# A change to a kernel

A Trainium2 kernel in Tile for eight cores. Each change is traced through the code before it is run; then its result is given, and at the end why.

## The inputs

From the reference program:

~~~python
kernel_name = 'mk_seq_preln_d1_jaxref_r8_db6601'
~~~

The reference program's inputs, by name, type and shape, before any split over the cores:

~~~text
L0_attn_resid: bfloat16 [4, 512, 512]
L0_attn_Wq: bfloat16 [512, 512]
L0_attn_Wk: bfloat16 [512, 128]
L0_attn_Wv: bfloat16 [512, 128]
L0_attn_Wo: bfloat16 [512, 512]
L0_ffn_W_gate: bfloat16 [1376, 512]
L0_ffn_W_up: bfloat16 [1376, 512]
L0_ffn_W_down: bfloat16 [512, 1376]
~~~

## The kernel

This version passes the check below.

~~~python
import math
import ml_dtypes
import numpy as np
import concourse.bass as bass
from concourse import mybir
ACT = mybir.ActivationFunctionType
ALU = mybir.AluOpType
AX = mybir.AxisListType
BF = mybir.dt.bfloat16
F32 = mybir.dt.float32
NEG = -1.0e30
GROUPS = [list(range(8))]
FT = [128] * 10 + [96]
T_COS, T_SIN, T_CQ, T_MN = 0, 256, 512, 768
T_W = 896
SAFE = 1.0e30
C_ID, C_S, C_RM, C_K1, C_COS, C_SIN = 0, 128, 640, 644, 645, 1157
C_A, C_W = 645, 1669
def input_shard_spec():
    every = ("core_a", "core_b", "hbm")
    return {
        "L0_attn_resid": (("core_a", "core_b"), None, None),
        "L0_ffn_W_gate": (every, None),
        "L0_ffn_W_up": (every, None),
        "L0_ffn_W_down": (every, None),
    }
def _rope_tables(pos):
    theta, factor, hi, lo, l0 = 500000.0, 32.0, 4.0, 1.0, 1024
    f32 = np.float32
    idx = np.arange(0, 16, 2, dtype=f32) / f32(16)
    freq = (f32(1.0 / (2.0 * math.pi)) * np.power(f32(theta), -idx)).astype(f32)
    scaled = np.where(freq < f32(lo / l0), freq / f32(factor), freq)
    smooth = np.clip((f32(l0) * freq - f32(lo)) / f32(hi - lo), 0.0, 1.0).astype(f32)
    fsm = (1.0 - smooth) * (freq / f32(factor)) + smooth * freq
    mid = (freq >= f32(lo / l0)) & (freq <= f32(hi / l0))
    freq = np.where(mid, fsm, scaled).astype(f32)
    phase = (f32(2.0 * math.pi) * pos.astype(f32)[:, None] * freq[None, :]).astype(f32)
    emb = np.concatenate([phase, phase], axis=-1)
    return np.cos(emb), np.sin(emb)
def _shift(pos):
    return np.where(pos == 0, 0.0, np.where(pos < 16, 15.0, np.where(pos < 64, 35.0, 50.0)))
def _tables():
    t = np.zeros((2, 128, T_W), np.float32)
    m = np.zeros((2, 128, 256), np.float32)
    for h in range(2):
        i = np.arange(256)
        pos = 128 * (i // 64) + 64 * h + i % 64
        cos, sin = _rope_tables(pos)
        t[h, :, T_COS : T_COS + 256] = np.tile(cos.T, (8, 1))
        t[h, :, T_SIN : T_SIN + 256] = np.tile(sin.T, (8, 1))
        t[h, 16::32, T_CQ : T_CQ + 256] = -4.0 * _shift(pos)
        p, q = np.arange(128)[:, None], np.arange(128)[None, :] % 64
        m[h] = np.where(np.arange(256)[None, :] <= pos[0:128, None], 0.0, NEG)
        t[h, :, T_MN : T_MN + 128] = np.where(p <= 64 * h + q, 3.0e38, 0.0)
    c = np.zeros((128, C_W), np.float32)
    c[:, C_ID : C_ID + 128] = np.eye(128)
    rot = np.zeros((128, 128), np.float32)
    for g in range(8):
        for d in range(8):
            rot[16 * g + d + 8, 16 * g + d] = -1.0
            rot[16 * g + d, 16 * g + d + 8] = 1.0
    for s in range(2):
        sel = np.zeros((128, 128), np.float32)
        for g in range(s, 8, 2):
            for d in range(16):
                sel[16 * g + d, 32 * (g // 2) + d] = 1.0
        c[:, C_S + 256 * s : C_S + 256 * s + 128] = sel
        c[:, C_S + 256 * s + 128 : C_S + 256 * s + 256] = rot @ sel
    for gi in range(4):
        c[32 * gi : 32 * gi + 32, C_RM + gi] = 1.0
    c[16::32, C_K1] = 1.0
    cos, sin = _rope_tables(np.arange(512))
    c[:, C_COS : C_COS + 512] = np.tile(cos.T, (8, 1))
    c[:, C_SIN : C_SIN + 512] = np.tile(sin.T, (8, 1))
    return tuple(a.astype(ml_dtypes.bfloat16) for a in (t, c, m))
def kernel(tc, ins, outs):
    nc = tc.nc
    x = ins["L0_attn_resid"]
    wq, wk, wv, wo = (ins["L0_attn_W" + n] for n in "qkvo")
    wg, wu, wd = (ins["L0_ffn_W_" + n] for n in ("gate", "up", "down"))
    out = outs[0]
    tab_np, con_np, msk_np = _tables()
    tab_d = nc.inline_tensor(tab_np, name="rope_and_masks")
    con_d = nc.inline_tensor(con_np, name="constants")
    msk_d = nc.inline_tensor(msk_np, name="causal_mask")
    with (
        tc.sbuf_pool(name="sb", bufs=1) as sb,
        tc.sbuf_pool(name="wk2", bufs=2) as w2,
        tc.sbuf_pool(name="wk4", bufs=4) as w4,
        tc.sbuf_pool(name="wp", bufs=6) as wp,
        tc.psum_pool(name="psc", bufs=1) as psc,
        tc.psum_pool(name="ps2", bufs=2) as ps2,
        tc.psum_pool(name="psm", bufs=3) as psm,
    ):
        xt = sb.tile([128, 4, 512], BF, name="xt")
        con = sb.tile([128, C_W], BF, name="con")
        wq_s = sb.tile([128, 4, 512], BF, name="wq_s")
        wk_s = sb.tile([128, 4, 128], BF, name="wk_s")
        wv_s = sb.tile([128, 4, 128], BF, name="wv_s")
        wo_s = sb.tile([128, 4, 512], BF, name="wo_s")
        wgn = sb.tile([128, 2, 2, 512], BF, name="wgn")
        wdn = sb.tile([64, 1376], BF, name="wdn")
        tab = sb.tile([128, T_W], BF, name="tab")
        xo = sb.tile([128, 2, 512], BF, name="xo")
        nhalf = sb.tile([128, 4], F32, name="nhalf")
        nc.gpsimd.memset(nhalf[:], -0.5)
        warm = sb.tile([128, 512], BF, name="warm")
        nc.vector.memset(warm[:], 0.0)
        nc.sync.dma_start(out=xt[:, 0, :], in_=x[0, 0:128, :])
        nc.scalar.dma_start(out=xt[:, 1, :], in_=x[0, 128:256, :])
        nc.sync.dma_start(out=wk_s[:], in_=wk.rearrange("(p k) n -> p k n", p=128))
        nc.sync.dma_start(out=con[:, 0:C_A], in_=con_d[:, 0:C_A])
        nc.scalar.dma_start(out=wq_s[:], in_=wq.rearrange("(p k) n -> p k n", p=128))
        nc.scalar.dma_start(out=con[:, C_A:], in_=con_d[:, C_A:])
        nc.sync.dma_start(out=xt[:, 2:4, :], in_=x[0, 256:512, :].rearrange("(j p) d -> p j d", p=128))
        nc.scalar.dma_start(out=wgn[:, 0, 0, :], in_=wg[0:128, :])
        nc.scalar.dma_start(out=wgn[0:44, 0, 1, :], in_=wg[128:172, :])
        h = nc.sync.snap(nc.sync.partition_id() % 2)
        nc.sync.dma_start(out=tab[:], in_=tab_d[bass.ds(h, 1)].rearrange("o p w -> (o p) w"))
        nc.sync.dma_start(out=wgn[:, 1, 0, :], in_=wu[0:128, :])
        nc.sync.dma_start(out=wgn[0:44, 1, 1, :], in_=wu[128:172, :])
        nc.sync.dma_start(out=wdn[:], in_=wd[:, :])
        nc.sync.dma_start(out=wv_s[:], in_=wv.rearrange("(p k) n -> p k n", p=128))
        for jj in range(2):
            nc.sync.dma_start(
                out=xo[64 * jj : 64 * jj + 64, :, :],
                in_=x.rearrange("o (t jj two p) d -> two jj p (o t) d", two=2, p=64, jj=2)[bass.ds(h, 1), jj].rearrange(
                    "o p t d -> (o p) t d"
                ),
            )
        nc.sync.dma_start(out=wo_s[:], in_=wo.rearrange("(k p) n -> p k n", p=128))
        msk = sb.tile([128, 256], BF, name="msk")
        nc.sync.dma_start(out=msk[:], in_=msk_d[bass.ds(h, 1)].rearrange("o p w -> (o p) w"))
        ident = con[:, C_ID : C_ID + 128]
        def warmup(n):
            pw = psc.tile([128, 512], F32, name="cx")
            for _ in range(n):
                nc.tensor.matmul(pw[:], lhsT=warm[:, 0:128], rhs=warm[:], start=True, stop=True)
        vaug = sb.tile([128, 4, 8, 17], BF, name="vaug")
        nc.gpsimd.memset(vaug[:], 1.0)
        mine = sb.tile([128, 2080], BF, name="mine")
        nc.gpsimd.memset(mine[96:128, 2016:2080], 0.0)
        wall = sb.tile([128, 8, 2080], BF, name="wall")
        left = sb.tile([128, 2, 4, 8, 44], BF, name="left")
        pd, pl = [], []
        for i in range(4):
            if i < 2:
                t_ = sb.tile([128, 2, 4, 128], BF, name=f"pl{i}")
                nc.vector.memset(t_[:, :, :, 0:64], 0.0)
                pl.append(t_)
            t_ = sb.tile([128, 4, 256], BF, name=f"pd{i}")
            nc.vector.memset(t_[:, :, 0:64], 0.0)
            pd.append(t_)
        rmask = sb.tile([128, 5], F32, name="rmask")
        class Norm:
            def __init__(self, srcs, dsts):
                self.srcs, self.dsts, self.n = srcs, dsts, len(srcs)
                self.st = w4.tile([128, 2, 6], F32, name="st")
                self.mv = w4.tile([128, 2, 2], F32, name="mv")
                self.rs = w4.tile([128, 2], F32, name="rs")
            def stats(self, i):
                nc.vector.bn_stats(out=self.st[:, i, :], in_=self.srcs[i])
                nc.vector.bn_aggr(out=self.mv[:, i, :], in_=self.st[:, i, :])
            def power(self):
                n = self.n
                nc.vector.tensor_scalar(
                    out=self.rs[:, 0:n], in0=self.mv[:, 0:n, 1], scalar1=1e-5, scalar2=None, op0=ALU.add
                )
                nc.gpsimd.tensor_tensor(out=self.rs[:, 0:n], in0=self.rs[:, 0:n], in1=nhalf[:, 0:n], op=ALU.pow)
            def apply(self, pool=0):
                for i in reversed(range(self.n)):
                    (nc.gpsimd if i < pool else nc.vector).tensor_scalar(
                        out=self.dsts[i],
                        in0=self.srcs[i],
                        scalar1=self.mv[:, i, 0:1],
                        scalar2=self.rs[:, i : i + 1],
                        op0=ALU.subtract,
                        op1=ALU.mult,
                    )
        xT = sb.tile([128, 4, 4, 128], BF, name="xT")
        qa = sb.tile([128, 2, 2, 4, 128], BF, name="qa")
        kz = sb.tile([128, 4, 2, 256], BF, name="kz")
        kps = [sb.tile([128, 2, 256], BF, name=f"kp{t}") for t in range(2)]
        wq_v = sb.tile([128, 4, 4, 128], BF, name="wq_v")
        class Half:
            def __init__(self, t):
                self.t = t
                self.xn = w2.tile([128, 2, 512], BF, name="xn")
                self.ln = Norm([xt[:, 2 * t, :], xt[:, 2 * t + 1, :]], [self.xn[:, 0, :], self.xn[:, 1, :]])
            def transpose(self, i, copy):
                pt = psm.tile([128, 4, 128], BF, name="mm")
                for k in range(4):
                    nc.tensor.transpose(pt[:, k, :], self.xn[:, i, :].rearrange("p (c k) -> p k c", k=4)[:, k], ident)
                copy(out=xT[:, :, 2 * self.t + i, :], in_=pt[:])
            def kproj(self):
                self.pk = psm.tile([128, 256], F32, name="mm")
                for k in range(4):
                    nc.tensor.matmul(
                        self.pk[:],
                        lhsT=wk_s[:, k, :],
                        rhs=xT[:, k, 2 * self.t : 2 * self.t + 2, :].rearrange("p j q -> p (j q)"),
                        start=k == 0,
                        stop=k == 3,
                    )
            def kab(self):
                self.ab = w2.tile([128, 2, 256], BF, name="abk")
                for r, o in ((0, C_COS + 256 * self.t), (1, C_SIN + 256 * self.t)):
                    nc.vector.tensor_tensor(out=self.ab[:, r], in0=self.pk[:], in1=con[:, o : o + 256], op=ALU.mult)
            def selk(self):
                pp = psm.tile([128, 2, 256], F32, name="mm")
                for s in range(2):
                    for r in range(2):
                        o = C_S + 256 * s + 128 * r
                        nc.tensor.matmul(
                            pp[:, s, :], lhsT=con[:, o : o + 128], rhs=self.ab[:, r], start=r == 0, stop=r == 1
                        )
                nc.scalar.activation(out=kps[self.t][:], in_=pp[:], func=ACT.Identity, bias=rmask[:, 4:5], scale=1.0)
            def kzs(self, gi, eng=nc.vector):
                eng.tensor_scalar(
                    out=kz[:, gi],
                    in0=kps[0][:],
                    scalar1=rmask[:, gi : gi + 1],
                    scalar2=None,
                    op0=ALU.mult,
                )
            def qproj(self):
                self.pq = psm.tile([128, 4, 128], F32, name="mm")
                for hh in range(4):
                    for k in range(4):
                        nc.tensor.matmul(
                            self.pq[:, hh, :],
                            lhsT=wq_v[:, k, hh],
                            rhs=xT[:, k, 2 * self.t : 2 * self.t + 2, bass.ds(hq, 64)],
                            start=k == 0,
                            stop=k == 3,
                        )
                self.qraw = w2.tile([128, 4, 128], BF, name="qraw")
                nc.scalar.copy(out=self.qraw[:], in_=self.pq[:])
            def qab_(self, eng=nc.vector):
                self.qab = w2.tile([128, 2, 4, 128], BF, name="abq")
                for r, o in ((0, T_COS + 128 * self.t), (1, T_SIN + 128 * self.t)):
                    eng.tensor_tensor(
                        out=self.qab[:, r],
                        in0=self.qraw[:],
                        in1=tab[:, o : o + 128].unsqueeze(1).broadcast_to([128, 4, 128]),
                        op=ALU.mult,
                    )
            def selq(self):
                self.ps = []
                for s in range(2):
                    ps = psm.tile([128, 4, 128], F32, name="mm")
                    for r in range(2):
                        o = C_S + 256 * s + 128 * r
                        nc.tensor.matmul(
                            ps.rearrange("p a q -> p (a q)"),
                            lhsT=con[:, o : o + 128],
                            rhs=self.qab[:, r].rearrange("p a q -> p (a q)"),
                            start=r == 0,
                            stop=r == 1,
                        )
                    self.ps.append(ps)
            def qas(self, s):
                o = T_CQ + 128 * self.t
                nc.vector.tensor_tensor(
                    out=qa[:, self.t, s],
                    in0=self.ps[s][:],
                    in1=tab[:, o : o + 128].unsqueeze(1).broadcast_to([128, 4, 128]),
                    op=ALU.add,
                )
            def vproj(self):
                t = self.t
                pv = psm.tile([128, 2, 128], F32, name="mm")
                for i in range(2):
                    for k in range(4):
                        nc.tensor.matmul(
                            pv[:, i, :], lhsT=xT[:, k, 2 * t + i, :], rhs=wv_s[:, k, :], start=k == 0, stop=k == 3
                        )
                return lambda: nc.scalar.copy(
                    out=vaug[:, 2 * t : 2 * t + 2].rearrange("p j g e -> p (j g) e")[:, :, 0:16],
                    in_=pv.rearrange("p j (g d) -> p (j g) d", g=8),
                )
        def weights_gu(i, copy):
            pa = ps2.tile([128, 4, 256], BF, name="sc")
            for k in range(4):
                nc.tensor.transpose(pa[:, k, 0:128], wgn[:, i, 0, 128 * k : 128 * k + 128], ident)
            for k in range(4):
                nc.tensor.transpose(pa[:, k, 128:172], wgn[0:44, i, 1, 128 * k : 128 * k + 128], ident[0:44, 0:44])
            return lambda: copy(
                out=mine[:, 688 * i : 688 * i + 688].rearrange("p (k f) -> p k f", k=4), in_=pa[:, :, 0:172]
            )
        dstd = mine[:, 1376:2080].rearrange("p (i d) -> p i d", i=11)
        wdv = wdn.rearrange("p (r f) -> p r f", r=8)
        stg = sb.tile([64, 352], BF, name="stg")
        def weights_dn():
            pa = psm.tile([128, 11, 64], BF, name="mm")
            for i in range(11):
                src = wdv[:, i, 0:128] if i < 8 else stg[:, 128 * (i - 8) : min(128 * (i - 7), 352)]
                nc.tensor.transpose(pa[0 : FT[i], i, :], src, ident[0:64, 0:64])
            def evac():
                nc.scalar.mul(out=dstd[:, 0:10, :], in_=pa[:, 0:10], mul=0.5)
                nc.scalar.mul(out=dstd[0:96, 10, :], in_=pa[0:96, 10], mul=0.5)
            return evac
        def gather():
            with tc.collective(replica_groups=GROUPS, shared_outs=[wall[:]], sems=1) as cc:
                inc = cc.remote_dma_broadcast_einops(wall[:], mine[:], remote_sem=cc.sems[0], repeat="R p f -> S p R f")
                yield
                cc.wait_inc(cc.sems[0], inc, acquire=[wall[:]])
            for w in range(2):
                nc.gpsimd.tensor_copy(
                    out=left[:, w],
                    in_=wall[:, :, 688 * w : 688 * w + 688].rearrange("p r (k f) -> p k r f", k=4)[:, :, :, 128:172],
                )
        ctxn = sb.tile([128, 2, 512], BF, name="ctxn")
        rng = sb.tile([128, 2, 4, 16], F32, name="rng")
        state = {"pd": 0}
        state.update(cx=None, raw=[], ready=[])
        def mask():
            work = state["raw"].pop(0)
            pt = work[-1]
            nc.vector.tensor_tensor(
                out=pt[:, :, 64:192],
                in0=pt[:, :, 64:192],
                in1=tab[:, T_MN : T_MN + 128].unsqueeze(1).broadcast_to([128, 4, 128]),
                op=ALU.min,
            )
            state["ready"].append(work)
        def context():
            t, s, gi, ptiles, pt = state["ready"].pop(0)
            g = 2 * gi + s
            if gi == 0:
                state["cx"] = psc.tile([128, 16, 17], F32, name="cx")
            cx = state["cx"]
            for hh in range(4):
                for kb, p in enumerate(ptiles):
                    nc.tensor.matmul(
                        cx[:, 4 * gi + hh, :],
                        lhsT=p[:, hh, :],
                        rhs=vaug[:, kb, g, :],
                        start=kb == 0,
                        stop=kb == len(ptiles) - 1,
                    )
            if gi < 3:
                return
            den, rc = rng[:, 0, 2 * t + s], rng[:, 1, 2 * t + s]
            nc.vector.tensor_scalar(out=den, in0=cx[:, :, 16], scalar1=1e-37, scalar2=None, op0=ALU.max)
            nc.vector.reciprocal(out=rc, in_=den)
            nc.vector.tensor_tensor(
                out=ctxn[:, t, :].rearrange("p (gi s e) -> p gi s e", gi=4, s=2)[:, :, s, :].rearrange(
                    "p gi (hh d) -> p gi hh d", hh=4
                ),
                in0=cx[:, :, 0:16].rearrange("p (gi hh) d -> p gi hh d", gi=4),
                in1=rc.rearrange("p (gi hh) -> p gi hh", gi=4).unsqueeze(3).broadcast_to([128, 4, 4, 16]),
                op=ALU.mult,
            )
        def flush(lag=0):
            while len(state["raw"]) > (lag > 0):
                mask()
            while len(state["raw"]) + len(state["ready"]) > lag:
                context()
        def step(s, gi):
            ptiles = []
            k0, k1 = kz[:, gi, s, 0:128], kz[:, gi, s, 128:256]
            sd = ps2.tile([128, 3, 256], F32, name="sc")
            for i, (kk, q0) in enumerate(((k1, 64), (k0, 0), (k0, 64))):
                nc.tensor.matmul(sd[:, i], lhsT=kk, rhs=qa[:, 0, s, :, q0 : q0 + 64], start=True, stop=True)
            pt = pd[state["pd"] % 4]
            state["pd"] += 1
            nc.scalar.activation(
                out=pt[:, :, 64:256].rearrange("p h (b q) -> p b h q", b=3),
                in_=sd.rearrange("p b (h q) -> p b h q", h=4),
                func=ACT.Exp,
                scale=0.25,
            )
            ptiles += [pt[:, :, 128:256], pt[:, :, 0:128]]
            state["raw"].append((0, s, gi, ptiles, pt))
            flush(2)
        def pair(s, gp):
            p = []
            for kb in range(4):
                q0 = 64 if kb == 3 else 0
                sc = ps2.tile([128, 2, 512], F32, name="sc")
                scv = sc[:, :, 0 : 4 * (128 - q0)]
                for j in range(2):
                    r = 32 * (2 * gp + j)
                    nc.tensor.matmul(
                        scv[:, j],
                        lhsT=kps[kb // 2][r : r + 32, s, 128 * (kb % 2) : 128 * (kb % 2) + 128],
                        rhs=qa[r : r + 32, 1, s, :, q0:128],
                        start=True,
                        stop=True,
                    )
                if kb == 3:
                    pt = pl[gp]
                else:
                    pt = wp.tile([128, 2, 4, 128], BF, name="p")
                nc.scalar.activation(
                    out=pt[:, :, :, q0:128],
                    in_=scv.rearrange("p j (h q) -> p j h q", h=4),
                    func=ACT.Exp,
                    scale=0.25,
                )
                p.append(pt)
                if kb >= 2:
                    v = pt[:, :, :, q0 : q0 + 64].rearrange("p j h q -> p (j h) q")
                    nc.vector.tensor_tensor(
                        out=v,
                        in0=v,
                        in1=tab[:, T_MN : T_MN + 64].unsqueeze(1).broadcast_to([128, 8, 64]),
                        op=ALU.min,
                    )
                if kb < 3:
                    yield
            for j in range(2):
                state["ready"].append((1, s, 2 * gp + j, [t_[:, j] for t_ in p], None))
            yield
        y = sb.tile([128, 2, 512], BF, name="y")
        recv = sb.tile([128, 2, 8, 512], BF, name="recv")
        def tail(t, again=False):
            ctxT = w2.tile([128, 4, 128], BF, name="ctxT")
            pt = psm.tile([128, 4, 128], BF, name="mm")
            for k in range(4):
                nc.tensor.transpose(pt[:, k, :], ctxn[:, t, 128 * k : 128 * k + 128], ident)
            nc.vector.tensor_copy(out=ctxT[:], in_=pt[:])
            yield
            po = psm.tile([128, 512], F32, name="mm")
            nc.tensor.matmul(po[:], lhsT=ident, rhs=xo[:, t, :], start=True, stop=False)
            for k in range(4):
                nc.tensor.matmul(po[:], lhsT=ctxT[:, k, :], rhs=wo_s[:, k, :], start=False, stop=k == 3)
            x1 = w2.tile([128, 512], F32, name="x1")
            x2 = w2.tile([128, 512], BF, name="x2")
            ln = Norm([po[:]], [x2[:]])
            ln.stats(0)
            ln.power()
            nc.scalar.copy(out=x1[:], in_=po[:])
            ln.apply()
            yield
            x2T = w2.tile([128, 4, 128], BF, name="x2T")
            pt = psm.tile([128, 4, 128], BF, name="mm")
            for k in range(4):
                nc.tensor.transpose(pt[:, k, :], x2[:, 128 * k : 128 * k + 128], ident)
            nc.vector.tensor_copy(out=x2T[:], in_=pt[:])
            yield
            hT = w2.tile([128, 11, 128], BF, name="hT")
            py = psm.tile([128, 512], F32, name="mm")
            def down(i0, i1):
                for i in range(i0, i1):
                    m = FT[i]
                    nc.tensor.matmul(
                        py[:],
                        lhsT=hT[0:m, i, :],
                        rhs=wall[0:m, :, 1376 + 64 * i : 1376 + 64 * i + 64],
                        start=i == 0,
                        stop=i == 10,
                    )
            groups = ((0, 2), (2, 4), (4, 6), (6, 8), (8, 10), (10, 11))
            for n_, (i0, i1) in enumerate(groups):
                m, n = FT[i0], i1 - i0
                if t or n_ >= 3:
                    pgu = ps2.tile([128, 2, 2, 128], F32, name="sc")
                else:
                    pgu = psm.tile([128, 2, 2, 128], F32, name="mm")
                th = w2.tile([128, 2, 128], BF, name="th")
                ga = w2.tile([128, 2, 128], BF, name="ga")
                for w in range(2):
                    for i in range(i0, i1):
                        for k in range(4):
                            if i < 8:
                                lt = wall[:, i, 688 * w + 172 * k : 688 * w + 172 * k + 128]
                            else:
                                lt = left[:, w, k].rearrange("p r f -> p (r f)")[:, 128 * (i - 8) : 128 * (i - 8) + FT[i]]
                            nc.tensor.matmul(
                                pgu[0:m, w, i - i0, :], lhsT=lt, rhs=x2T[:, k, :], start=k == 0, stop=k == 3
                            )
                    if w == 0:
                        nc.scalar.activation(out=th[0:m, 0:n], in_=pgu[0:m, 0, 0:n], func=ACT.Tanh, scale=0.5)
                        nc.vector.scalar_tensor_tensor(
                            out=ga[0:m, 0:n],
                            in0=th[0:m, 0:n],
                            scalar=1.0,
                            in1=pgu[0:m, 0, 0:n],
                            op0=ALU.add,
                            op1=ALU.mult,
                        )
                    else:
                        nc.vector.tensor_tensor(
                            out=hT[0:m, i0:i1, :], in0=ga[0:m, 0:n], in1=pgu[0:m, 1, 0:n], op=ALU.mult
                        )
                    yield
                if n_:
                    down(*groups[n_ - 1])
                    yield
            down(*groups[-1])
            yield
            nc.vector.tensor_tensor(out=y[:, t, :], in0=py[:], in1=x1[:], op=ALU.add)
            with tc.collective(replica_groups=GROUPS, shared_outs=[recv[:, t]], sems=1) as cc:
                inc = cc.remote_dma_broadcast_einops(
                    recv[:, t], y[:, t, :], remote_sem=cc.sems[0], repeat="R p f -> S p R f"
                )
                cc.wait_inc(cc.sems[0], inc, acquire=[recv[:, t]])
            ov = out.rearrange("b (t jj h p) d -> t jj h p b d", t=2, jj=2, h=2)
            for jj in range(2):
                for hh in range(2):
                    (nc.gpsimd if again else nc.sync).dma_start(
                        out=ov[t, jj, hh],
                        in_=recv[64 * jj : 64 * jj + 64, t].rearrange("p (b h) d -> h p b d", h=2)[hh],
                    )
        def drive(gen, n):
            for _ in range(n):
                next(gen, None)
        t0, t1 = tail(0), tail(1)
        E = mybir.EngineType
        pcopy = nc.gpsimd.tensor_copy
        h0, h1 = Half(0), Half(1)
        with tc.manual_schedule(engines={E.PE, E.DVE, E.Activation, E.Pool}):
            hq = nc.tensor.snap(64 * (nc.tensor.partition_id() % 2))
            warmup(11)
            h0.ln.stats(0)
            h0.ln.stats(1)
            h0.ln.power()
            h0.ln.apply()
            nc.vector.tensor_copy(out=rmask[:], in_=con[:, C_RM : C_RM + 5])
            for k in range(4):
                (pcopy if k % 2 else nc.scalar.copy)(
                    out=wq_v[:, k].rearrange("p hh (g e) -> p hh g e", g=8),
                    in_=wq_s[:, k, :].rearrange("p (g hh e) -> p hh g e", g=8, hh=4),
                )
            h0.transpose(0, nc.scalar.copy)
            h0.transpose(1, nc.vector.tensor_copy)
            warmup(1)
            h0.kproj()
            h0.qproj()
            h0.kab()
            pcopy(out=stg.rearrange("p (r f) -> p r f", r=8), in_=wdv[:, :, 128:172])
            h1.ln.stats(0)
            e0 = weights_gu(0, nc.scalar.copy)
            h0.selk()
            h0.qab_()
            e0()
            h1.ln.stats(1)
            h1.ln.power()
            e1 = weights_gu(1, nc.scalar.copy)
            h0.selq()
            h0.kzs(0)
            e1()
            h0.qas(0)
            dn = weights_dn()
            dn()
            step(0, 0)
            ga = gather()
            next(ga)
            h0.kzs(1)
            v0 = h0.vproj()
            v0()
            h0.kzs(2)
            h1.ln.apply(1)
            step(0, 1)
            h1.transpose(1, nc.scalar.copy)
            h0.kzs(3)
            step(0, 2)
            h0.qas(1)
            step(0, 3)
            h1.transpose(0, nc.vector.tensor_copy)
            step(1, 0)
            h1.kproj()
            step(1, 1)
            h1.kab()
            h1.qproj()
            step(1, 2)
            h1.selk()
            step(1, 3)
            h1.qab_()
            v1 = h1.vproj()
            flush()
            v1()
            h1.selq()
            h1.qas(0)
            drive(t0, 1)
            p0, p1, p2, p3 = pair(0, 0), pair(0, 1), pair(1, 0), pair(1, 1)
            drive(p0, 2)
            drive(t0, 1)
            h1.qas(1)
            drive(p0, 1)
            next(ga, None)
            drive(p0, 1)
            drive(t0, 1)
            drive(p1, 1)
            flush()
            for p_, f in ((p1, 1), (p1, 1), (p1, 1), (p2, 2), (p2, 1), (p2, 1), (p2, 1), (p3, 1), (p3, 0), (p3, 0), (p3, 0)):
                drive(t0, f)
                drive(p_, 1)
                if p_ is not p1:
                    flush()
            drive(t0, 1)
            flush()
            drive(t0, 2)
            drive(t1, 1)
            drive(t0, 1)
            drive(t1, 1)
            drive(t0, 6)
            drive(t1, 1)
        drive(t0, 99)
        okp = sb.tile([128, 129], F32, name="okp")
        ok = sb.tile([128, 16], BF, name="ok")
        oks = sb.tile([128, 8, 16], BF, name="oks")
        nc.gpsimd.memset(ok[:], 1.0)
        nc.vector.tensor_scalar(
            out=okp[:, 0:128], in0=rng.rearrange("p c a b -> p (c a b)"), scalar1=SAFE, scalar2=None, op0=ALU.is_le
        )
        nc.vector.tensor_reduce(out=ok[:, 0:1], in_=okp[:, 0:128], axis=AX.X, op=ALU.min)
        with tc.collective(replica_groups=GROUPS, shared_outs=[oks[:]], sems=1) as cc:
            inc = cc.remote_dma_broadcast_einops(oks[:], ok[:], remote_sem=cc.sems[0], repeat="R p f -> S p R f")
            cc.wait_inc(cc.sems[0], inc, acquire=[oks[:]])
        drive(t1, 4)
        nc.vector.tensor_reduce(out=okp[:, 128:129], in_=oks.rearrange("p r f -> p (r f)"), axis=AX.X, op=ALU.min)
        one = sb.tile([128, 1], F32, name="one")
        nc.vector.memset(one[:], 1.0)
        pc = psc.tile([128, 16, 17], F32, name="cx")
        nc.tensor.matmul(pc[0:1, 0, 0:1], lhsT=okp[:, 128:129], rhs=one[:], start=True, stop=True)
        flag = sb.tile([1, 1], mybir.dt.int32, name="flag")
        nc.vector.tensor_scalar(out=flag[:], in0=pc[0:1, 0, 0:1], scalar1=127.5, scalar2=None, op0=ALU.is_lt)
        drive(t1, 99)
        def true_max():
            ident32 = sb.tile([128, 128], F32, name="ident32")
            nc.vector.tensor_copy(out=ident32[:], in_=ident)
            dm = sb.tile([128, 4, 32], F32, name="dm")
            nc.vector.memset(dm[:], 0.0)
            for t in range(2):
                n = 256 * (t + 1)
                for s in range(2):
                    for hh in range(4):
                        for gi in range(4):
                            ps = psm.tile([128, 512], F32, name="mm")
                            r = slice(32 * gi, 32 * gi + 32)
                            for i in range(t + 1):
                                nc.tensor.matmul(
                                    ps[:, 256 * i : 256 * i + 256],
                                    lhsT=qa[r, t, s, hh, :],
                                    rhs=kps[i][r, s, :],
                                    start=True,
                                    stop=i < t,
                                )
                            nc.tensor.matmul(ps[:, n - 256 : n], lhsT=ident, rhs=msk[:], start=False, stop=True)
                            nc.vector.tensor_reduce(
                                out=dm[:, gi, 16:17], in_=ps[:, 0:n], axis=AX.X, op=ALU.max, negate=True
                            )
                        pt = psm.tile([128, 128], F32, name="mm")
                        nc.tensor.transpose(pt[:], dm.rearrange("p g e -> p (g e)"), ident32[:])
                        nc.vector.tensor_tensor(
                            out=qa[:, t, s, hh, :], in0=qa[:, t, s, hh, :], in1=pt[:], op=ALU.add
                        )
        bad = nc.values_load(flag[:], engines=(E.PE, E.DVE, E.Activation, E.Pool))
        with tc.If(bad != 0):
            true_max()
            for t in range(2):
                for i in range(8):
                    if t == 0:
                        step(i // 4, i % 4)
                    elif i % 2 == 0:
                        drive(pair(i // 4, i % 4 // 2), 9)
                        flush()
                flush()
                drive(tail(t, True), 99)
~~~

## The check

Each version is built for the chip and then run in the instruction-level simulator with its race detector on. The run must end, and the outputs must be finite and agree with the reference within bounds. A version can fail by a data race, a semaphore race, a deadlock, NaN or inf, wrong values, a read of memory that it has not written, or a refusal by the build. The simulator fills memory that was never written with NaN and refuses most reads of bytes that still belong to an earlier tile. Tile gives a tile its slot at its first write; tiles of one tag take their slots in the order in which the code first writes them, while other ready work may be reordered; a deadlock over slots is found when the kernel is built.

## Change 1, to the kernel above

~~~diff
--- before.py
+++ after.py
@@ -455,7 +455,7 @@
             groups = ((0, 2), (2, 4), (4, 6), (6, 8), (8, 10), (10, 11))
             for n_, (i0, i1) in enumerate(groups):
                 m, n = FT[i0], i1 - i0
-                if t or n_ >= 3:
+                if t or n_ >= 4:
                     pgu = ps2.tile([128, 2, 2, 128], F32, name="sc")
                 else:
                     pgu = psm.tile([128, 2, 2, 128], F32, name="mm")
@@ -585,19 +585,21 @@
             drive(t0, 1)
             drive(p1, 1)
             flush()
-            for p_, f in ((p1, 1), (p1, 1), (p1, 1), (p2, 2), (p2, 1), (p2, 1), (p2, 1), (p3, 1), (p3, 0), (p3, 0), (p3, 0)):
-                drive(t0, f)
-                drive(p_, 1)
-                if p_ is not p1:
+            order = "a1a1a1a2Fa2a2a2a3Fa3a3a3aaaFaab"
+            for c in order:
+                if c == "a":
+                    drive(t0, 1)
+                elif c == "F":
                     flush()
-            drive(t0, 1)
-            flush()
-            drive(t0, 2)
-            drive(t1, 1)
+                elif c == "b":
+                    drive(t1, 1)
+                else:
+                    drive((p0, p1, p2, p3)[int(c)], 1)
             drive(t0, 1)
             drive(t1, 1)
-            drive(t0, 6)
+            drive(t0, 4)
             drive(t1, 1)
+        drive(t0, 99)
         drive(t0, 99)
         okp = sb.tile([128, 129], F32, name="okp")
         ok = sb.tile([128, 16], BF, name="ok")
~~~

### Trace

1. The diff, in order.
 - `if t or n_ >= 4`: for `t == 0`, group `n_ == 3` (chunks 6 and 7) takes `pgu` from `psm` tag `mm` instead of `ps2` tag `sc`.
 - The tuple loop becomes a walk of `order`. It re-times `t0`, `t1`, `p2`, `p3` and `flush()`, touching tags `sc`, `mm`, `cx`, `p` and tiles `pl`, `ctxn`.
 - The drives after the loop become t0 1, t1 1, t0 4, t1 1.
 - A second `drive(t0, 99)` is added after the `manual_schedule` block.

2. Size of the moved tile. `[128, 2, 2, 128]` F32 is 512 × 4 = 2048 bytes per partition, one bank. `mm` already holds tiles of that size (`po`, `py`). PSUM use stays at `psc` 1 + `ps2` 2×2 + `psm` 3 = 8 banks. No matmul output spans two banks: each writes 128 columns.

3. Yield numbering of `tail`. Y1 is `ctxT`, Y2 is `po` through `ln.apply`, Y3 is `x2T`. Group 0 gives Y4 and Y5 (no `down`). Group 1 gives Y6, Y7, Y8 (`down(0,2)`); group 2 Y9 to Y11; group 3 Y12 to Y14; group 4 Y15 to Y17; group 5 Y18 to Y20; the last `down` is Y21. The 22nd `next` runs the add into `y`, the collective and the output DMAs.

4. Counts before the change. Three drives of `t0` come before the loop. The loop's `f` values sum to 1+1+1+2+1+1+1+1 = 9, reaching Y12. Then 1, 2, 1 and 6 give 13, 15, 16 and 22. So `t0` ends inside the block, before the third drive of `t1`.

5. Counts after it. The string splits as `a1 a1 a1 a2 F a2 a2 a2 a3 F a3 a3 a3 aaa F aa b`. The `a`s number 3+1+3+1+3+3+2 = 16, so `t0` stands at Y19 after the loop. Then 1 gives Y20 and 4 gives Y21, the ending, and two no-ops through `next(gen, None)`. `t0` again ends inside the block between the second and third drives of `t1`. The added `drive(t0, 99)` does nothing. `t1` still receives three drives in the block.

6. Do the pairs all finish? `pair` yields after kb 0, 1 and 2, then appends to `ready` and yields, so four drives complete it. `p1` had one and gets three; `p2` gets 1+3; `p3` gets 1+3. All three append their two work items. Digits 1, 2, 3 index the right tuple entries.

7. Are the contexts issued in time?
 - First `F`, after `p2` drive 1: `p1` items, gi 2 and 3 of s=0, closing that `cx` through the `ctxn` multiply.
 - Second `F`, after `p3` drive 1: `p2` items, gi 0 (new `cx`) and 1.
 - Third `F`: `p3` items, gi 2 and 3 of s=1, writing the second half of `ctxn[:, 1]`.
 - `b` follows, and reads `ctxn[:, 1]` in `tail(1)`. Both halves are written earlier in program order. The dropped `flush()` calls would have found empty lists: `raw` was drained before the loop, and `pair` goes to `ready` directly.

8. Could a probability tile be overwritten before use? Tag `p` has 6 slots. Tiles 1–3 are `p0`, 4–6 `p1`, 7–9 `p2`, 10–12 `p3`. Tile 7 replaces tile 1, whose readers were traced in the `flush()` just before the loop. Tile 10 replaces tile 4, read at the first `F`, ahead of `p3` drive 1. Tiles 11 and 12 replace 5 and 6, read at the same `F`. `pl[0]` is rewritten at `p2` drive 4, after `p0`'s contexts; `pl[1]` at `p3` drive 4, after `p1`'s. All eviction waits point backwards in the trace.

9. `cx` has one slot. The s=1 tile's first write is at the second `F`; the last reads of the s=0 tile, `den` and the `ctxn` multiply, are at the first `F`. Closed.

10. Can `mm` deadlock with the extra tile? First writes by `t0`: `pt`, `po`, `pt`, pgu0 at Y4, pgu1 at Y6, `py` at Y8, pgu2 at Y9, pgu3 at Y12. At Y8, pgu0 (last read at Y5) and pgu1 (last read at Y7) are both finished with by earlier instructions. From there `py` keeps one slot to the end, leaving two. pgu2 is done at Y10, pgu3 at Y13, where the `hT` multiply reads `pgu[..., 1, ...]`. At most `py` and one `pgu` are live together.

 `t1` then joins. Its first drive (`b`) comes at Y19: live are `py` and `pt`. Its second, after Y20: `py` and `po`, with `ln.stats`, `scalar.copy` and `ln.apply` all inside that segment. Its third follows the end of `t0`, with `py` read by the add. The older `mm` tiles, including `h1.ps` read by `h1.qas(1)`, have their last reads before the loop. With engines held in code order, every slot wait is on an earlier instruction, so no cycle forms.

11. Does `sc` improve or clash? During the pair drives, `t0` runs Y4 to Y14, all of whose `pgu` tiles are now `mm`; pairs have both `sc` slots. Groups 4 and 5 start at Y15, after `p3`'s last drive, and each lives only over two adjacent yields. No clash.

12. Bank hazards and accumulation in the moved group. The `w` and `i` groups of pgu3 are opened and closed one after another: k from 0 to 3, then the next. The Trainium skill's PSUM page says `first_mm` clears bits of the whole bank for the quadrants written, not data; finished columns therefore stay. `py` is an open accumulation across Y8 to Y21, so the question is whether any `start=True` can hit its bank. `py` owns its `mm` slot throughout, and pgu3 is in another slot, so it cannot. The Tanh read against the `w == 1` matmuls in one bank is ordered by Tile's same-bank tracking, the layout being the same tile shape.

13. Inputs of the advanced steps. `tail(0)` first reads `wall` at Y4, after `next(ga, None)` traced the `wait_inc` and the `left` copies. `left` is read at Y15 onwards, later still. `hT` chunks 6 and 7, written at Y13, feed `down(6,8)` at Y17. `x1` and `x2T` were written at Y2 and Y3. Reads all follow writes.

14. Tags of `w2` with two bufs: `ctxT`, `x1`, `x2`, `x2T` hold one tile for each tail. `th` and `ga` turn over per group, with both used up inside a group. `hT` and `py` of `t1` are first written in its fourth and later drives, which still lie after `drive(t0, 99)`. Closed.

15. Collective order: `y[:, 0]` and its broadcast still precede `t1`'s third segment and the `ok` broadcast; the buffers and `sems=1` use are unaltered. `tail(0, True)` under `tc.If` also uses `mm` for group 3; steps 10 and 12 hold there, since the first writes of `mm` run in code order and `py` plus two `pgu` fit three slots.

16. Weighing. No fault was found. The riskiest new access is pgu3 in `mm` beside the open `py`; three slots and the last read at Y13, `out=hT[0:m, i0:i1, :]`, close it. Arithmetic is unaltered; only issue order and one bank choice differ. The forecast is a pass, with a small remainder for builder slot behaviour.

Verdict before the run: it passes the check (chance of passing: 93 in 100).

### Result

The version passed the check.

## Why change 1 passed

A near version read memory that it had not written, or went out of bounds:

~~~text
concourse.bass_interp.WorkerFailure: Worker process crashed during simulation: 1 (exit code 1), 2 (exit code 1), 3 (exit code 1), 4 (exit code 1), 5 (exit code 1), 6 (exit code 1), 7 (exit code 1), 8 (exit code 1)
Worker 1 raised RuntimeError: Attempt to read data for sbuf tensor rng_177 (id: 38) accessed memory that's partially uninitialized
(The other workers' errors are in this exception's `raised`, and on stderr.)
~~~

From that version to this one:

~~~diff
--- before.py
+++ after.py
@@ -586,5 +586,5 @@
             drive(p1, 1)
             flush()
-            order = "a1a1a1a2Fa1a2a2a3Fa3aaa3aaFaab"
+            order = "a1a1a1a2Fa2a2a2a3Fa3a3a3aaaFaab"
             for c in order:
                 if c == "a":
~~~

The place most easily broken is the drive count in `order`. `pair` appends its two work items to `state["ready"]` only in its fourth segment, because `if kb < 3: yield` gives three earlier stops. In the passing string, `p1` had one drive before the loop and gets three. `p2` and `p3` get four each, and an `F` follows each completion.

The near string has ten digits where the passing one has eleven. It spends a fourth `1` on the already finished `p1`, a no-op through `next(gen, None)`, and leaves `p2` and `p3` with three drives each. Their items never reach `ready`, so `context()` never runs for t=1, s=1. The slices `rng[:, 0, 3]` and `rng[:, 1, 3]` stay unwritten, 32 of the 128 columns.

The message names `rng_177` as partially uninitialized. The reader that fits is the comparison into `okp[:, 0:128]`, which reads all of `rng`; the only other reads of `rng`, in `context()`, follow their own writes. The same omission leaves half of `ctxn[:, 1]` unwritten; the message does not mention it.

The rule comes from code and message: every pair must be driven four times and flushed before `rng` is read. The moved `pgu` is safe because `mm` has three slots and at most `py` and one `pgu` of `t0` are live.

On a chip. No chip run of this version is shown, and a pass in the simulator leaves that open.

The trace in hindsight. The forecast was right. Step 6 decided it, with step 7 placing each flush before `b`; step 7 names `ctxn` but not `rng`, the tensor in the near message.

Step 7 is false in "The dropped `flush()` calls would have found empty lists". A flush stood after every `p2` and `p3` drive, so those after each pair's fourth drive would have found two items; the printed `F`s drain those items later, which is safe for the slots as step 8 shows.

The other counts hold on recount: 16 `a`s, Y19 after the loop, Y14 at `p3`'s last drive. The result settles the slot-behaviour doubt for the build.

To carry over. When a schedule of generators is rewritten as a string, count the drives each generator needs to reach its side effects, and check that a flush follows the last one before any reader of what they write.
